# A change to a kernel

A Trainium2 kernel in raw Bass. Each change is traced through the code before it is run; then its result is given, and at the end why.

## The inputs

From the reference program:

~~~python
kernel_name = 'mk_conv_preact_d1_conv_nhwc128_34a615'
_drawn_inputs = setup_inputs
def setup_inputs(seed: int = 0):
    np.random.seed(seed)
    _w = jnp.asarray
    def _rec_inputs():
        import jax
        import jax.numpy as jnp
        _gk = jax.random.key(seed)
        x = -1.904e-05 + 0.9999 * jax.random.normal(jax.random.fold_in(_gk, 1), (8, 200, 288, 128), jnp.float32)
        return x
    x = _rec_inputs()
    def _L0_conv_setup():
        import jax, jax.numpy as jnp
        import numpy as np
        B, N, L, D, K = (8, 200, 288, 128, 128)
        key = jax.random.key(seed)
        ks = jax.random.split(key, 6)
        s = 1.0 / np.sqrt(D)
        return {'X': jax.random.normal(ks[0], (B, N, L, D), dtype=jnp.float32), 'pattern': jax.random.normal(ks[1], (K, D), dtype=jnp.float32), 'Wq': jax.random.normal(ks[2], (D, D), dtype=jnp.float32) * s, 'bq': jax.random.normal(ks[3], (D,), dtype=jnp.float32) * s, 'Wk': jax.random.normal(ks[4], (D, D), dtype=jnp.float32) * s, 'bk': jax.random.normal(ks[5], (D,), dtype=jnp.float32) * s}
    _L0_conv_all = _L0_conv_setup()
    _L0_conv_in = {k: v for k, v in _L0_conv_all.items() if k in ('pattern', 'Wq', 'bq', 'Wk', 'bk', )}
    del _L0_conv_all
    return {
        "x": x,
        "L0_conv_pattern": _L0_conv_in["pattern"],
        "L0_conv_Wq": _L0_conv_in["Wq"],
        "L0_conv_bq": _L0_conv_in["bq"],
        "L0_conv_Wk": _L0_conv_in["Wk"],
        "L0_conv_bk": _L0_conv_in["bk"],
    }
def setup_inputs(seed=0):
    import zlib
    import numpy as np
    out = dict(_drawn_inputs(seed))
    spreads = {}
    factors = {'L0_conv_bq': 4.64, 'L0_conv_bk': 8.0}
    for name, (base, spread) in spreads.items():
        noise = np.random.default_rng([zlib.crc32(name.encode()), seed]).standard_normal(out[name].shape)
        drawn = base * np.exp(spread * noise) if base else spread * noise
        out[name] = jnp.asarray(drawn.astype(out[name].dtype))
    for name, factor in factors.items():
        out[name] = (out[name] * factor).astype(out[name].dtype)
    return out
~~~

## The kernel

This version passes the check below.

~~~python
from contextlib import ExitStack
import concourse.bass as bass
from concourse import mybir
ALU = mybir.AluOpType
ACT = mybir.ActivationFunctionType
F32 = mybir.dt.float32
AX_X = mybir.AxisListType.X
P = 128
TILES = 3
GROUP_CHUNK = 3
CHUNK_T = TILES * GROUP_CHUNK
CHUNKS = 10
BODY = GROUP_CHUNK * CHUNKS
SLAB_CHUNKS = 5
SLAB_T = CHUNK_T * SLAB_CHUNKS
SLAB_BUFS = 5
RESIDENT = 4
RES_CHUNKS = RESIDENT * SLAB_CHUNKS
RES_BODIES = RES_CHUNKS // CHUNKS
NG = 32
EPS = 1e-5
XBUFS = CHUNKS
REFILL_LAG = 9
RING = 3
BANKS = 2
LOWEST = -3.0e38
LEAD = 4
def program(nc, x, pattern, Wq, bq, Wk, bk, out):
    B, H, W_, C = x.shape
    K = pattern.shape[0]
    assert C == P and K == P
    tokens = H * W_
    batch_t = tokens // P
    batch_chunks = batch_t // CHUNK_T
    bodies = batch_chunks // CHUNKS
    slabs = batch_chunks // SLAB_CHUNKS
    assert batch_t == bodies * CHUNKS * CHUNK_T and slabs == 2 * SLAB_BUFS and RES_BODIES * CHUNKS == RES_CHUNKS
    assert tokens == P * batch_t
    all_bodies = B * bodies
    CW = C // NG
    W1 = C + 1
    inv_sqrt_d = float(C) ** -0.5
    half_count = SLAB_T * CW // 2
    means = slabs * 2
    x_chunks = x.rearrange("b h w c -> (b h w c)").rearrange("(n p f) -> n p f", p=P, f=CHUNK_T * C)
    out_chunks = out.rearrange("b h w c -> (b h w c)").rearrange("(n p f) -> n p f", p=P, f=CHUNK_T * C)
    with ExitStack() as ctx:
        def sb(name, shape, dt=F32):
            return ctx.enter_context(nc.sbuf_tensor(name, shape, dt))
        def sem(name):
            return ctx.enter_context(nc.semaphore(name))
        slab = sb("slab", [P, SLAB_BUFS, SLAB_CHUNKS, CHUNK_T * C])
        x_sb = sb("x_sb", [P, XBUFS, CHUNK_T * C])
        xT_sb = sb("xT_sb", [P, RING, TILES * P])
        shift_sb = sb("shift_sb", [P, RING, TILES * K])
        top = sb("top", [P, RING, TILES])
        prob_sb = sb("prob_sb", [P, RING, TILES * P])
        y_sb = sb("y_sb", [P, RING, TILES * C])
        rsum = sb("rsum", [P, RING, TILES])
        ident = sb("ident", [P, P])
        mean_w = sb("mean_w", [P, P])
        pat_aug = sb("pat_aug", [P, W1])
        Wq_sb = sb("Wq_sb", [P, C])
        Wk_sb = sb("Wk_sb", [P, C])
        bq_sb = sb("bq_sb", [P, 1])
        bk_sb = sb("bk_sb", [P, 1])
        WkT_sb = sb("WkT_sb", [P, P])
        patT_sb = sb("patT_sb", [P, P])
        patkT_sb = sb("patkT_sb", [P, K])
        A_sb = sb("A_sb", [P, K])
        bias_c = sb("bias_c", [P, K])
        M_sb = sb("M_sb", [P, K])
        bias_sb = sb("bias_sb", [P, K])
        M_next = sb("M_next", [P, K])
        bias_next = sb("bias_next", [P, K])
        stats = sb("stats", [P, NG, slabs, 6])
        mean_sum = sb("mean_sum", [P, NG])
        dev = sb("dev", [P, NG, means])
        dev2 = sb("dev2", [P, NG, means])
        spread = sb("spread", [P, NG, means])
        spread_sum = sb("spread_sum", [P, NG])
        by_channel = sb("by_channel", [P, 2, NG, CW])
        neg_mean = sb("neg_mean", [P, 1])
        var_eps = sb("var_eps", [P, 1])
        minus_half = sb("minus_half", [P, 1])
        rstd = sb("rstd", [P, 1])
        def banks(name):
            return ctx.enter_context(nc.psum_tensor(name, [P, BANKS, 512], F32))
        xT_ps = banks("xT_ps")
        logit_ps = banks("logit_ps")
        turn_ps = banks("turn_ps")
        mix_ps = banks("mix_ps")
        x_turned = sem("x_turned")
        x_cols = sem("x_cols")
        logits_ready = sem("logits_ready")
        maxed = sem("maxed")
        shifted = sem("shifted")
        logits_turned = sem("logits_turned")
        probs = sem("probs")
        mixed = sem("mixed")
        recips = sem("recips")
        scaled = sem("scaled")
        added = sem("added")
        per_group = [x_turned, x_cols, logits_ready, maxed, shifted, logits_turned,
                     probs, mixed, recips, scaled, added]
        x_loaded = [sem(f"x_loaded{i}") for i in range(XBUFS)]
        out_stored = [sem(f"out_stored{i}") for i in range(2)]
        slab_loaded = [sem(f"slab_loaded{i}") for i in range(SLAB_BUFS)]
        slab_used = sem("slab_used")
        consts_loaded = sem("consts_loaded")
        pool_const = sem("pool_const")
        vec_const = sem("vec_const")
        set_pe = sem("set_pe")
        set_dve = sem("set_dve")
        norm_pe = sem("norm_pe")
        norm_dve = sem("norm_dve")
        norm_pool = sem("norm_pool")
        block = ctx.enter_context(nc.Block())
        def done(g):
            return g + 1 + LEAD
        def work_chunk(a):
            return batch_chunks - RES_CHUNKS + a if a < RES_CHUNKS else a - RES_CHUNKS
        def x_place(a):
            if a < RES_CHUNKS:
                return slab[:, (slabs - RESIDENT + a // SLAB_CHUNKS) % SLAB_BUFS, a % SLAB_CHUNKS, :]
            return x_sb[:, a % XBUFS, :]
        def x_columns(it, k):
            cols = slice(k % GROUP_CHUNK * TILES * C, (k % GROUP_CHUNK + 1) * TILES * C)
            return x_place(first_chunk(it) + k // GROUP_CHUNK)[:, cols]
        def first_chunk(it):
            return it * CHUNKS if isinstance(it, int) and it < RES_BODIES else RES_CHUNKS
        def slab_landed(b, j):
            return (b * (slabs // SLAB_BUFS) + j // SLAB_BUFS + 1) * 16 * SLAB_CHUNKS
        def steps(n, first, count, stages):
            for k in range(first, first + count):
                for f, lag in stages:
                    if k >= lag:
                        f(n, k - lag)
        def drain_steps(n, stages):
            for k in range(BODY, BODY + max(lag for _, lag in stages)):
                for f, lag in stages:
                    if k - lag < BODY:
                        f(n, k - lag)
        def all_batches(eng, fill, unrolled, stages, drain_stages=None):
            def first_bodies(b, unrolled, ahead):
                for it in range(unrolled):
                    steps(b * bodies + it, fill, BODY, stages(b, it, ahead))
                if unrolled < bodies - 1:
                    with eng.Fori(unrolled, bodies - 1) as it:
                        steps(b * bodies + it, fill, BODY, stages(b, it, ahead))
            steps(0, 0, fill, stages(0, 0, False))
            with eng.Fori(0, B - 1) as b:
                first_bodies(b, unrolled, True)
                steps(b * bodies + (bodies - 1), fill, BODY, stages(b, bodies - 1, True))
            first_bodies(B - 1, min(unrolled, RES_BODIES), False)
            last = stages(B - 1, bodies - 1, False)
            steps(all_bodies - 1, fill, BODY - fill, last)
            drain_steps(all_bodies - 1, drain_stages or last)
        def tile(ap, buf, t, width=P, step=P):
            return ap[:, buf, t * step:t * step + width]
        NORM_PE, NORM_DVE = 3, 13
        MEAN_AT, MOMENTS_AT, BIAS_AT = 24, 26, 29
        RSTD_AT = 22
        SPARE = TILES * K
        @block.sync
        def _(sp):
            for dst, src in ((Wk_sb[:, :], Wk), (pat_aug[:, 0:C], pattern), (Wq_sb[:, :], Wq),
                             (bq_sb[:, :], bq.rearrange("(p a) -> p a", a=1)),
                             (bk_sb[:, :], bk.rearrange("(p a) -> p a", a=1))):
                sp.dma_start(dst, src).then_inc(consts_loaded, 16)
            def load_piece(b, j, i):
                sp.dma_start(slab[:, j % SLAB_BUFS, i, :],
                             x_chunks[b * batch_chunks + (j * SLAB_CHUNKS + i)]).then_inc(slab_loaded[j % SLAB_BUFS], 16)
            def load_slab(b, j):
                for i in range(SLAB_CHUNKS):
                    load_piece(b, j, i)
            def load_again(b, i):
                sp.dma_start(x_sb[:, i % XBUFS, :], x_chunks[b * batch_chunks + i]).then_inc(x_loaded[i % XBUFS], 16)
            for j in range(SLAB_BUFS):
                load_slab(0, j)
            for j in range(SLAB_BUFS, slabs):
                sp.wait_ge(slab_used, j - SLAB_BUFS + 1)
                load_slab(0, j)
            for i in range(XBUFS):
                load_again(0, i)
            sp.wait_ge(slab_used, SLAB_BUFS + 1)
            load_slab(1, 0)
            with_work = {2: (1, 5), 3: (1, 6), 4: (1, 7), 5: (1, 8), 6: (1, 9), 7: (2, 0)}
            def wait_stored(b, a):
                sp.wait_ge(out_stored[a % 2], (b * (batch_chunks // 2) + (a // 2 + 1)) * 16)
            def refill(b, a, ahead):
                if a < RES_CHUNKS:
                    if ahead:
                        load_piece(b + 1, 1 + a // SLAB_CHUNKS, a % SLAB_CHUNKS)
                else:
                    nxt = a - RES_CHUNKS + XBUFS
                    if nxt < batch_chunks - RES_CHUNKS:
                        load_again(b, nxt)
                    elif ahead:
                        load_again(b + 1, nxt - (batch_chunks - RES_CHUNKS))
            def batch(b, ahead):
                for a in range(batch_chunks):
                    sp.wait_ge(added, done(b * (bodies * BODY) + (a * GROUP_CHUNK + GROUP_CHUNK - 1)))
                    sp.dma_start(out_chunks[b * batch_chunks + work_chunk(a)],
                                 x_place(a)).then_inc(out_stored[a % 2], 16)
                    step, j = with_work.get(a // SLAB_CHUNKS, (B, 0))
                    if step <= ahead:
                        if a % SLAB_CHUNKS == 0:
                            sp.wait_ge(slab_used, (b + step) * slabs + (j - SLAB_BUFS + 1))
                        load_piece(b + step, j, a % SLAB_CHUNKS)
                    if a > 0:
                        wait_stored(b, a - 1)
                        refill(b, a - 1, ahead)
                wait_stored(b, batch_chunks - 1)
                refill(b, batch_chunks - 1, ahead)
            with sp.Fori(0, B - 2) as b:
                batch(b, 2)
            batch(B - 2, 1)
            batch(B - 1, 0)
        @block.gpsimd
        def _(pool):
            for s in per_group:
                pool.sem_inc(s, LEAD)
            pool.memset(ident[:, :], 0.0).then_inc(pool_const, 1)
            pool.memset(mean_w[:, :], 1.0 / (P * means)).then_inc(pool_const, 1)
            pool.memset(minus_half[:, :], -0.5).then_inc(pool_const, 1)
            pool.wait_ge(pool_const, 3)
            pool.affine_select(out=ident[:, :], in_=ident[:, :], compare_op=ALU.not_equal, fill=1.0,
                               base=0, pattern=[[-1, P]], channel_multiplier=1).then_inc(pool_const, 1)
            def inverse_std(b):
                pool.wait_ge(norm_dve, b * NORM_DVE + 9)
                pool.tensor_tensor(rstd[:, :], var_eps[:, :], minus_half[:, :], ALU.pow).then_inc(norm_pool, 1)
            def body(b, it, ahead):
                n = b * bodies + it
                for k in range(BODY):
                    if ahead and k == RSTD_AT:
                        inverse_std(b + 1)
                    pool.wait_ge(scaled, done(n * BODY + k))
                    pool.tensor_tensor(x_columns(it, k), x_columns(it, k), y_sb[:, k % RING, :],
                                       ALU.add).then_inc(added, 1)
            def batch(b, ahead):
                for it in range(RES_BODIES):
                    body(b, it, False)
                with pool.Fori(RES_BODIES, bodies - 1) as it:
                    body(b, it, False)
                body(b, bodies - 1, ahead)
            inverse_std(0)
            with pool.Fori(0, B - 1) as b:
                batch(b, True)
            batch(B - 1, False)
        @block.scalar
        def _(act):
            def evacuate_x(n, k):
                g = n * BODY + k
                act.wait_ge(x_turned, done(g))
                act.wait_ge(logits_ready, done(g - RING))
                act.activation(xT_sb[:, k % RING, :], xT_ps[:, k % BANKS, 0:TILES * P],
                               ACT.Copy).then_inc(x_cols, 1)
            def exponential(n, k):
                g = n * BODY + k
                act.wait_ge(logits_turned, done(g))
                act.wait_ge(mixed, done(g - RING))
                act.activation(prob_sb[:, k % RING, :], turn_ps[:, k % BANKS, 0:TILES * P],
                               ACT.Exp).then_inc(probs, 1)
            def scale(n, k):
                g = n * BODY + k
                act.wait_ge(recips, done(g))
                act.wait_ge(added, done(g - RING))
                for t in range(TILES):
                    last = act.activation(tile(y_sb, k % RING, t), tile(mix_ps, k % BANKS, t, C, W1),
                                          ACT.Copy, scale=rsum[:, k % RING, t:t + 1])
                last.then_inc(scaled, 1)
            stages = [(evacuate_x, 0), (scale, 4), (exponential, 2)]
            all_batches(act, 4, 0, lambda b, it, ahead: stages)
        @block.vector
        def _(dve):
            dve.memset(pat_aug[:, C:W1], 1.0).then_inc(vec_const, 1)
            dve.wait_ge(set_pe, 1)
            dve.tensor_copy(WkT_sb[:, :], xT_ps[:, 0, 0:P]).then_inc(set_dve, 1)
            dve.tensor_copy(patT_sb[:, :], xT_ps[:, 0, P:2 * P]).then_inc(set_dve, 1)
            dve.wait_ge(set_pe, 2)
            dve.tensor_scalar(patkT_sb[:, :], logit_ps[:, 0, 0:K], bk_sb[:, 0:1], None, ALU.add).then_inc(set_dve, 1)
            dve.wait_ge(set_pe, 3)
            dve.tensor_scalar(A_sb[:, :], turn_ps[:, 0, 0:K], inv_sqrt_d, None, ALU.mult).then_inc(set_dve, 1)
            dve.tensor_scalar(bias_c[:, :], turn_ps[:, 0, K:2 * K], inv_sqrt_d, None, ALU.mult).then_inc(set_dve, 1)
            def slab_stats(buf, j, group):
                view = slab[:, buf].rearrange("p i (t g e) -> p (i t) g e", g=NG, e=CW)
                return dve.bn_stats(stats[:, group, j, :], view[:, :, group, :])
            RECIP_LAG = 3
            def normalisation(b):
                step = [0]
                def link(ins):
                    step[0] += 1
                    ins.then_inc(norm_dve, 1)
                    dve.wait_ge(norm_dve, b * NORM_DVE + step[0])
                def by_channels(i, s):
                    link(dve.tensor_copy(by_channel[:, i], s[:, :].unsqueeze(2).broadcast_to((P, NG, CW))))
                part = stats[:, :, :, :].rearrange("p g s (h f) -> p g (s h) f", f=3)
                def sum_of_means():
                    dve.wait_ge(slab_used, (b + 1) * slabs)
                    link(dve.tensor_reduce(mean_sum[:, :], part[:, :, :, 1], AX_X, ALU.add))
                    by_channels(0, mean_sum)
                def deviations():
                    dve.wait_ge(norm_pe, b * NORM_PE + 1)
                    mean = logit_ps[:, MEAN_AT % BANKS, SPARE:SPARE + NG].unsqueeze(2).broadcast_to((P, NG, means))
                    link(dve.tensor_tensor(dev[:, :, :], part[:, :, :, 1], mean, ALU.subtract))
                def squares():
                    link(dve.tensor_tensor(dev2[:, :, :], dev[:, :, :], dev[:, :, :], ALU.mult))
                    link(dve.scalar_tensor_tensor(out=spread[:, :, :], in0=part[:, :, :, 2],
                                                  scalar=1.0 / half_count, in1=dev2[:, :, :],
                                                  op0=ALU.mult, op1=ALU.add))
                def sum_of_squares():
                    link(dve.tensor_reduce(spread_sum[:, :], spread[:, :, :], AX_X, ALU.add))
                    by_channels(1, spread_sum)
                def moments():
                    dve.wait_ge(norm_pe, b * NORM_PE + 2)
                    got = logit_ps[:, MOMENTS_AT % BANKS, SPARE:SPARE + 2]
                    link(dve.tensor_scalar(neg_mean[:, :], got[:, 0:1], -1.0, None, ALU.mult))
                    link(dve.tensor_scalar(var_eps[:, :], got[:, 1:2], EPS, None, ALU.add))
                def scale_rows():
                    dve.wait_ge(norm_pool, b + 1)
                    link(dve.tensor_scalar(M_next[:, :], A_sb[:, :], rstd[:, 0:1], None, ALU.mult))
                def bias():
                    dve.wait_ge(norm_pe, b * NORM_PE + 3)
                    link(dve.tensor_tensor(bias_next[:, :], logit_ps[:, BIAS_AT % BANKS, SPARE:SPARE + K],
                                           bias_c[:, :], ALU.add))
                def switch():
                    link(dve.tensor_copy(M_sb[:, :], M_next[:, :]))
                return {MEAN_AT - 1: [sum_of_means], MEAN_AT: [deviations, squares],
                        MOMENTS_AT - 1: [sum_of_squares], MOMENTS_AT: [moments], BIAS_AT - 1: [scale_rows],
                        BIAS_AT: [bias, switch]}
            def switch_bias(b):
                dve.tensor_copy(bias_sb[:, :], bias_next[:, :]).then_inc(norm_dve, 1)
                dve.wait_ge(norm_dve, (b + 1) * NORM_DVE)
            def shift(n, k, between=()):
                g = n * BODY + k
                dve.wait_ge(logits_ready, done(g))
                for f in between:
                    f()
                if k >= RECIP_LAG:
                    reciprocal(n, k - RECIP_LAG)
                for t in range(TILES):
                    own = tile(logit_ps, k % BANKS, t)
                    last = dve.tensor_tensor_reduce(own, own, bias_sb[:, :], 1.0, LOWEST, ALU.add, ALU.max,
                                                    top[:, k % RING, t:t + 1])
                last.then_inc(maxed, 1)
                dve.wait_ge(maxed, done(g))
                dve.wait_ge(logits_turned, done(g - RING))
                dve.tensor_tensor(shift_sb[:, k % RING, :].rearrange("p (t k) -> p t k", t=TILES),
                                  logit_ps[:, k % BANKS, 0:TILES * K].rearrange("p (t k) -> p t k", t=TILES),
                                  top[:, k % RING, :].unsqueeze(2).broadcast_to((P, TILES, K)),
                                  ALU.subtract).then_inc(shifted, 1)
            def reciprocal(n, k):
                g = n * BODY + k
                dve.wait_ge(mixed, done(g))
                dve.wait_ge(scaled, done(g - RING))
                sums = mix_ps[:, k % BANKS, 0:TILES * W1].rearrange("p (t c) -> p t c", t=TILES)[:, :, C]
                dve.reciprocal(rsum[:, k % RING, :], sums).then_inc(recips, 1)
            stats_at = [0] + [j * GROUP_CHUNK * SLAB_CHUNKS + REFILL_LAG for j in range(1, RESIDENT)]
            even_from = RESIDENT * GROUP_CHUNK * SLAB_CHUNKS + REFILL_LAG
            stats_end = (bodies - 1) * BODY + MEAN_AT - 1 - RECIP_LAG
            stats_at += [even_from + (stats_end - even_from) * i // (slabs - RESIDENT)
                         for i in range(slabs - RESIDENT + 1)]
            def stages(b, it, ahead):
                norm = normalisation(b + 1) if ahead and it == bodies - 1 else {}
                def statistics(_, k):
                    at = it * BODY + (k - RECIP_LAG)
                    if at >= stats_end:
                        return
                    j = max(i for i in range(slabs) if stats_at[i] <= at)
                    begin, span = stats_at[j], stats_at[j + 1] - stats_at[j]
                    if at == begin:
                        dve.wait_ge(slab_loaded[j % SLAB_BUFS], slab_landed(b + 1, j))
                    for group in range((at - begin) * NG // span, (at - begin + 1) * NG // span):
                        last = slab_stats(j % SLAB_BUFS, j, group)
                        if group == NG - 1:
                            last.then_inc(slab_used, 1)
                def shift_and_norm(n, k):
                    if norm and k == BODY:
                        switch_bias(b + 1)
                    shift(n, k, norm.get(k, ()))
                return [(shift_and_norm, 0)] + ([(statistics, 0)] if ahead else [])
            with dve.Fori(0, slabs // SLAB_BUFS) as h:
                for buf in range(SLAB_BUFS):
                    dve.wait_ge(slab_loaded[buf], 16 * SLAB_CHUNKS * (h + 1))
                    for group in range(NG):
                        last = slab_stats(buf, h * SLAB_BUFS + buf, group)
                    last.then_inc(slab_used, 1)
            for fs in normalisation(0).values():
                for f in fs:
                    f()
            switch_bias(0)
            all_batches(dve, RECIP_LAG, bodies - 1, stages, [(reciprocal, RECIP_LAG)])
        @block.tensor
        def _(pe):
            pe.wait_ge(consts_loaded, 16 * 5)
            pe.wait_ge(pool_const, 4)
            pe.wait_ge(vec_const, 1)
            pe.transpose(xT_ps[:, 0, 0:P], Wk_sb[:, :], ident[:, :])
            pe.transpose(xT_ps[:, 0, P:2 * P], pat_aug[:, 0:C], ident[:, :]).then_inc(set_pe, 1)
            pe.wait_ge(set_dve, 2)
            pe.matmul(logit_ps[:, 0, 0:K], WkT_sb[:, :], patT_sb[:, :], start=True, stop=True).then_inc(set_pe, 1)
            pe.wait_ge(set_dve, 3)
            pe.matmul(turn_ps[:, 0, 0:K], Wq_sb[:, :], patkT_sb[:, :], start=True, stop=True)
            pe.matmul(turn_ps[:, 0, K:2 * K], bq_sb[:, :].broadcast_to((P, P)), patkT_sb[:, :],
                      start=True, stop=True).then_inc(set_pe, 1)
            pe.wait_ge(set_dve, 5)
            def norm_product(b, k):
                if k == MEAN_AT:
                    pe.wait_ge(norm_dve, b * NORM_DVE + 1)
                    pe.matmul(logit_ps[:, k % BANKS, SPARE:SPARE + NG], mean_w[:, :], mean_sum[:, :],
                              start=True, stop=True).then_inc(norm_pe, 1)
                if k == MOMENTS_AT:
                    pe.wait_ge(norm_dve, b * NORM_DVE + 7)
                    for i in range(2):
                        last = pe.matmul(logit_ps[:, k % BANKS, SPARE + i:SPARE + i + 1],
                                         by_channel[:, i].rearrange("p g e -> p (g e)"),
                                         mean_w[:, 0:1], start=True, stop=True)
                    last.then_inc(norm_pe, 1)
                if k == BIAS_AT:
                    pe.wait_ge(norm_dve, b * NORM_DVE + 10)
                    pe.matmul(logit_ps[:, k % BANKS, SPARE:SPARE + K], neg_mean[:, :].broadcast_to((P, P)),
                              M_next[:, :], start=True, stop=True).then_inc(norm_pe, 1)
                if k == BODY:
                    pe.wait_ge(norm_dve, b * NORM_DVE + 12)
            def turn_x(n, k, b, it):
                if k >= BODY:
                    k_next, k = k, k - BODY
                    b, it = (b + 1, 0) if isinstance(it, int) and it == bodies - 1 else (b, it + 1)
                    g = n * BODY + k_next
                else:
                    g = n * BODY + k
                if first_chunk(it) == RES_CHUNKS and k % GROUP_CHUNK == 0:
                    pe.wait_ge(x_loaded[k // GROUP_CHUNK], (b * (bodies - RES_BODIES) + (it - (RES_BODIES - 1))) * 16)
                pe.wait_ge(x_cols, done(g - BANKS))
                x_now = x_columns(it, k)
                for t in range(TILES):
                    last = pe.transpose(tile(xT_ps, k % BANKS, t), x_now[:, t * C:(t + 1) * C], ident[:, :])
                last.then_inc(x_turned, 1)
            def logits(n, k, next_batch=None):
                g = n * BODY + k
                pe.wait_ge(x_cols, done(g))
                pe.wait_ge(shifted, done(g - BANKS))
                if next_batch is not None:
                    norm_product(next_batch, k)
                for t in range(TILES):
                    last = pe.matmul(tile(logit_ps, k % BANKS, t), tile(xT_sb, k % RING, t), M_sb[:, :],
                                     start=True, stop=True)
                last.then_inc(logits_ready, 1)
            def turn_logits(n, k):
                g = n * BODY + k
                pe.wait_ge(shifted, done(g))
                pe.wait_ge(probs, done(g - BANKS))
                for t in range(TILES):
                    last = pe.transpose(tile(turn_ps, k % BANKS, t), tile(shift_sb, k % RING, t), ident[:, :])
                last.then_inc(logits_turned, 1)
            def mix(n, k):
                g = n * BODY + k
                pe.wait_ge(probs, done(g))
                pe.wait_ge(scaled, done(g - BANKS))
                for t in range(TILES):
                    last = pe.matmul(tile(mix_ps, k % BANKS, t, W1, W1), tile(prob_sb, k % RING, t), pat_aug[:, :],
                                     start=True, stop=True)
                last.then_inc(mixed, 1)
            def stages(b, it, ahead):
                carried = b + 1 if ahead and isinstance(it, int) and it == bodies - 1 else None
                return [(lambda n, k: turn_x(n, k, b, it), 0), (lambda n, k: logits(n, k, carried), 1),
                        (turn_logits, 2), (mix, 3)]
            for k in (MEAN_AT, MOMENTS_AT, BIAS_AT, BODY):
                norm_product(0, k)
            all_batches(pe, 3, RES_BODIES, stages)
_INS = ['x', 'L0_conv_pattern', 'L0_conv_Wq', 'L0_conv_bq', 'L0_conv_Wk', 'L0_conv_bk']
_OUTS = [((8, 200, 288, 128), 'float32')]
def kernel(**inputs):
    import numpy as _np
    import concourse.bacc as _bacc
    from concourse import mybir as _mybir
    from concourse.bass_utils import run_bass_kernel_spmd as _run
    nc = _bacc.Bacc("TRN2", target_bir_lowering=False, num_devices=1)
    arrays, args = {}, []
    for name in _INS:
        a = _np.ascontiguousarray(inputs[name])
        arrays[f"in_{name}_dram"] = a
        args.append(nc.dram_tensor(f"in_{name}_dram", a.shape, _mybir.dt.from_np(a.dtype), kind="ExternalInput").ap())
    for i, (shape, dtype) in enumerate(_OUTS):
        dt = _mybir.dt.from_np(_np.dtype(dtype))
        args.append(nc.dram_tensor(f"out_{i}_dram", shape, dt, kind="ExternalOutput").ap())
    program(nc, *args)
    r = _run(nc, [arrays], core_ids=[0])
    got = tuple(r.results[0][f"out_{i}_dram"] for i in range(len(_OUTS)))
    return got[0]
~~~

## The check

Each version is built for the chip and then run in the instruction-level simulator with its race detector on. The run must end, and the outputs must be finite and agree with the reference within bounds. A version can fail by a data race, a semaphore race, a deadlock, NaN or inf, wrong values, a read of memory that it has not written, or a refusal by the build. The simulator fills memory that was never written with NaN and refuses most reads of bytes that still belong to an earlier tile. The race detector takes semaphore waits and drains, with what follows from them, as order. Queue order serves between TensorE's matmuls and transposes, except in the row-tile case below; on another engine it does not order a compute instruction's write after an earlier compute instruction's read, whatever the distance. It also counts as data races, when nothing orders them, two engines on one PSUM bank and 32-partition quadrant, reads included; two matmuls from different row tiles of one tiling mode into one bank and quadrant; and two Pool instructions in which different Q7 cores both read or both write the same 16 partitions, the cores being counted from each operand's start partition. A wait on an engine's compute instruction covers its earlier compute instructions. Most reads of SBUF or PSUM bytes last written under another tensor's name are refused, padding included.

## Change 1, to the kernel above

~~~diff
--- before.py
+++ after.py
@@ -69,10 +69,8 @@
         patkT_sb = sb("patkT_sb", [P, K])
         A_sb = sb("A_sb", [P, K])
         bias_c = sb("bias_c", [P, K])
-        M_sb = sb("M_sb", [P, K])
-        bias_sb = sb("bias_sb", [P, K])
-        M_next = sb("M_next", [P, K])
-        bias_next = sb("bias_next", [P, K])
+        M_sb = sb("M_sb", [P, 2, K])
+        bias_sb = sb("bias_sb", [P, 2, K])
         stats = sb("stats", [P, NG, slabs, 6])
         mean_sum = sb("mean_sum", [P, NG])
         dev = sb("dev", [P, NG, means])
@@ -129,6 +127,8 @@
             return x_place(first_chunk(it) + k // GROUP_CHUNK)[:, cols]
         def first_chunk(it):
             return it * CHUNKS if isinstance(it, int) and it < RES_BODIES else RES_CHUNKS
+        def batch_at(b, it, k):
+            return b + 1 if k >= BODY and isinstance(it, int) and it == bodies - 1 else b
         def slab_landed(b, j):
             return (b * (slabs // SLAB_BUFS) + j // SLAB_BUFS + 1) * 16 * SLAB_CHUNKS
         def steps(n, first, count, stages):
@@ -158,9 +158,9 @@
             drain_steps(all_bodies - 1, drain_stages or last)
         def tile(ap, buf, t, width=P, step=P):
             return ap[:, buf, t * step:t * step + width]
-        NORM_PE, NORM_DVE = 3, 13
-        MEAN_AT, MOMENTS_AT, BIAS_AT = 24, 26, 29
-        RSTD_AT = 22
+        NORM_PE, NORM_DVE, NORM_POOL = 3, 9, 3
+        MEAN_AT, MOMENTS_AT, BIAS_AT = 24, 27, BODY
+        SQUARES_AT, RSTD_AT = 20, 23
         SPARE = TILES * K
         @block.sync
         def _(sp):
@@ -227,12 +227,21 @@
             pool.wait_ge(pool_const, 3)
             pool.affine_select(out=ident[:, :], in_=ident[:, :], compare_op=ALU.not_equal, fill=1.0,
                                base=0, pattern=[[-1, P]], channel_multiplier=1).then_inc(pool_const, 1)
+            def squares(b):
+                pool.wait_ge(norm_dve, b * NORM_DVE + 3)
+                pool.tensor_tensor(dev2[:, :, :], dev[:, :, :], dev[:, :, :], ALU.mult).then_inc(norm_pool, 1)
+                pool.wait_ge(norm_pool, b * NORM_POOL + 1)
+                own = stats[:, :, :, :].rearrange("p g s (h f) -> p g (s h) f", f=3)[:, :, :, 2]
+                pool.scalar_tensor_tensor(out=spread[:, :, :], in0=own, scalar=1.0 / half_count,
+                                          in1=dev2[:, :, :], op0=ALU.mult, op1=ALU.add).then_inc(norm_pool, 1)
             def inverse_std(b):
-                pool.wait_ge(norm_dve, b * NORM_DVE + 9)
+                pool.wait_ge(norm_dve, b * NORM_DVE + 7)
                 pool.tensor_tensor(rstd[:, :], var_eps[:, :], minus_half[:, :], ALU.pow).then_inc(norm_pool, 1)
             def body(b, it, ahead):
                 n = b * bodies + it
                 for k in range(BODY):
+                    if ahead and k == SQUARES_AT:
+                        squares(b + 1)
                     if ahead and k == RSTD_AT:
                         inverse_std(b + 1)
                     pool.wait_ge(scaled, done(n * BODY + k))
@@ -244,6 +253,7 @@
                 with pool.Fori(RES_BODIES, bodies - 1) as it:
                     body(b, it, False)
                 body(b, bodies - 1, ahead)
+            squares(0)
             inverse_std(0)
             with pool.Fori(0, B - 1) as b:
                 batch(b, True)
@@ -304,12 +314,8 @@
                     dve.wait_ge(norm_pe, b * NORM_PE + 1)
                     mean = logit_ps[:, MEAN_AT % BANKS, SPARE:SPARE + NG].unsqueeze(2).broadcast_to((P, NG, means))
                     link(dve.tensor_tensor(dev[:, :, :], part[:, :, :, 1], mean, ALU.subtract))
-                def squares():
-                    link(dve.tensor_tensor(dev2[:, :, :], dev[:, :, :], dev[:, :, :], ALU.mult))
-                    link(dve.scalar_tensor_tensor(out=spread[:, :, :], in0=part[:, :, :, 2],
-                                                  scalar=1.0 / half_count, in1=dev2[:, :, :],
-                                                  op0=ALU.mult, op1=ALU.add))
                 def sum_of_squares():
+                    dve.wait_ge(norm_pool, b * NORM_POOL + 2)
                     link(dve.tensor_reduce(spread_sum[:, :], spread[:, :, :], AX_X, ALU.add))
                     by_channels(1, spread_sum)
                 def moments():
@@ -318,21 +324,15 @@
                     link(dve.tensor_scalar(neg_mean[:, :], got[:, 0:1], -1.0, None, ALU.mult))
                     link(dve.tensor_scalar(var_eps[:, :], got[:, 1:2], EPS, None, ALU.add))
                 def scale_rows():
-                    dve.wait_ge(norm_pool, b + 1)
-                    link(dve.tensor_scalar(M_next[:, :], A_sb[:, :], rstd[:, 0:1], None, ALU.mult))
+                    dve.wait_ge(norm_pool, (b + 1) * NORM_POOL)
+                    link(dve.tensor_scalar(M_sb[:, b % 2, :], A_sb[:, :], rstd[:, 0:1], None, ALU.mult))
                 def bias():
                     dve.wait_ge(norm_pe, b * NORM_PE + 3)
-                    link(dve.tensor_tensor(bias_next[:, :], logit_ps[:, BIAS_AT % BANKS, SPARE:SPARE + K],
+                    link(dve.tensor_tensor(bias_sb[:, b % 2, :], logit_ps[:, BIAS_AT % BANKS, SPARE:SPARE + K],
                                            bias_c[:, :], ALU.add))
-                def switch():
-                    link(dve.tensor_copy(M_sb[:, :], M_next[:, :]))
-                return {MEAN_AT - 1: [sum_of_means], MEAN_AT: [deviations, squares],
-                        MOMENTS_AT - 1: [sum_of_squares], MOMENTS_AT: [moments], BIAS_AT - 1: [scale_rows],
-                        BIAS_AT: [bias, switch]}
-            def switch_bias(b):
-                dve.tensor_copy(bias_sb[:, :], bias_next[:, :]).then_inc(norm_dve, 1)
-                dve.wait_ge(norm_dve, (b + 1) * NORM_DVE)
-            def shift(n, k, between=()):
+                return {MEAN_AT - 2: [sum_of_means], MEAN_AT: [deviations], MOMENTS_AT - 1: [sum_of_squares],
+                        MOMENTS_AT: [moments], BIAS_AT - 1: [scale_rows], BIAS_AT: [bias]}
+            def shift(n, k, b, between=()):
                 g = n * BODY + k
                 dve.wait_ge(logits_ready, done(g))
                 for f in between:
@@ -341,7 +341,7 @@
                     reciprocal(n, k - RECIP_LAG)
                 for t in range(TILES):
                     own = tile(logit_ps, k % BANKS, t)
-                    last = dve.tensor_tensor_reduce(own, own, bias_sb[:, :], 1.0, LOWEST, ALU.add, ALU.max,
+                    last = dve.tensor_tensor_reduce(own, own, bias_sb[:, b % 2, :], 1.0, LOWEST, ALU.add, ALU.max,
                                                     top[:, k % RING, t:t + 1])
                 last.then_inc(maxed, 1)
                 dve.wait_ge(maxed, done(g))
@@ -358,7 +358,7 @@
                 dve.reciprocal(rsum[:, k % RING, :], sums).then_inc(recips, 1)
             stats_at = [0] + [j * GROUP_CHUNK * SLAB_CHUNKS + REFILL_LAG for j in range(1, RESIDENT)]
             even_from = RESIDENT * GROUP_CHUNK * SLAB_CHUNKS + REFILL_LAG
-            stats_end = (bodies - 1) * BODY + MEAN_AT - 1 - RECIP_LAG
+            stats_end = (bodies - 1) * BODY + MEAN_AT - 2 - RECIP_LAG
             stats_at += [even_from + (stats_end - even_from) * i // (slabs - RESIDENT)
                          for i in range(slabs - RESIDENT + 1)]
             def stages(b, it, ahead):
@@ -376,9 +376,7 @@
                         if group == NG - 1:
                             last.then_inc(slab_used, 1)
                 def shift_and_norm(n, k):
-                    if norm and k == BODY:
-                        switch_bias(b + 1)
-                    shift(n, k, norm.get(k, ()))
+                    shift(n, k, batch_at(b, it, k), norm.get(k, ()))
                 return [(shift_and_norm, 0)] + ([(statistics, 0)] if ahead else [])
             with dve.Fori(0, slabs // SLAB_BUFS) as h:
                 for buf in range(SLAB_BUFS):
@@ -389,7 +387,6 @@
             for fs in normalisation(0).values():
                 for f in fs:
                     f()
-            switch_bias(0)
             all_batches(dve, RECIP_LAG, bodies - 1, stages, [(reciprocal, RECIP_LAG)])
         @block.tensor
         def _(pe):
@@ -411,18 +408,16 @@
                     pe.matmul(logit_ps[:, k % BANKS, SPARE:SPARE + NG], mean_w[:, :], mean_sum[:, :],
                               start=True, stop=True).then_inc(norm_pe, 1)
                 if k == MOMENTS_AT:
-                    pe.wait_ge(norm_dve, b * NORM_DVE + 7)
+                    pe.wait_ge(norm_dve, b * NORM_DVE + 5)
                     for i in range(2):
                         last = pe.matmul(logit_ps[:, k % BANKS, SPARE + i:SPARE + i + 1],
                                          by_channel[:, i].rearrange("p g e -> p (g e)"),
                                          mean_w[:, 0:1], start=True, stop=True)
                     last.then_inc(norm_pe, 1)
                 if k == BIAS_AT:
-                    pe.wait_ge(norm_dve, b * NORM_DVE + 10)
+                    pe.wait_ge(norm_dve, b * NORM_DVE + 8)
                     pe.matmul(logit_ps[:, k % BANKS, SPARE:SPARE + K], neg_mean[:, :].broadcast_to((P, P)),
-                              M_next[:, :], start=True, stop=True).then_inc(norm_pe, 1)
-                if k == BODY:
-                    pe.wait_ge(norm_dve, b * NORM_DVE + 12)
+                              M_sb[:, b % 2, :], start=True, stop=True).then_inc(norm_pe, 1)
             def turn_x(n, k, b, it):
                 if k >= BODY:
                     k_next, k = k, k - BODY
@@ -437,14 +432,14 @@
                 for t in range(TILES):
                     last = pe.transpose(tile(xT_ps, k % BANKS, t), x_now[:, t * C:(t + 1) * C], ident[:, :])
                 last.then_inc(x_turned, 1)
-            def logits(n, k, next_batch=None):
+            def logits(n, k, b, next_batch=None):
                 g = n * BODY + k
                 pe.wait_ge(x_cols, done(g))
                 pe.wait_ge(shifted, done(g - BANKS))
                 if next_batch is not None:
                     norm_product(next_batch, k)
                 for t in range(TILES):
-                    last = pe.matmul(tile(logit_ps, k % BANKS, t), tile(xT_sb, k % RING, t), M_sb[:, :],
+                    last = pe.matmul(tile(logit_ps, k % BANKS, t), tile(xT_sb, k % RING, t), M_sb[:, b % 2, :],
                                      start=True, stop=True)
                 last.then_inc(logits_ready, 1)
             def turn_logits(n, k):
@@ -464,9 +459,9 @@
                 last.then_inc(mixed, 1)
             def stages(b, it, ahead):
                 carried = b + 1 if ahead and isinstance(it, int) and it == bodies - 1 else None
-                return [(lambda n, k: turn_x(n, k, b, it), 0), (lambda n, k: logits(n, k, carried), 1),
+                return [(lambda n, k: turn_x(n, k, b, it), 0), (lambda n, k: logits(n, k, batch_at(b, it, k), carried), 1),
                         (turn_logits, 2), (mix, 3)]
-            for k in (MEAN_AT, MOMENTS_AT, BIAS_AT, BODY):
+            for k in (MEAN_AT, MOMENTS_AT, BIAS_AT):
                 norm_product(0, k)
             all_batches(pe, 3, RES_BODIES, stages)
 _INS = ['x', 'L0_conv_pattern', 'L0_conv_Wq', 'L0_conv_bq', 'L0_conv_Wk', 'L0_conv_bk']
~~~

### Trace

1. The diff in order.
 - Buffers: `M_sb` and `bias_sb` become `[P, 2, K]`; `M_next` and `bias_next` go.
 - `batch_at(b, it, k)` is new and picks the half.
 - Constants: `NORM_DVE` 13→9, `NORM_POOL` 3, `MOMENTS_AT` 27, `BIAS_AT` = BODY = 30, `SQUARES_AT` 20, `RSTD_AT` 23.
 - Pool gains `squares` (`dev`, `dev2`, `stats`, `spread`, two `norm_pool` increments) and new wait counts.
 - DVE loses `squares`, `switch` and `switch_bias`; `scale_rows` and `bias` write the halves directly; `sum_of_means` moves to k=22 and `stats_end` drops by 1.
 - PE waits are renumbered; the `k == BODY` wait on `norm_dve` + 12 is removed; `logits` reads `M_sb[:, b % 2, :]`; the setup loop loses `BODY`.

2. Semaphore totals. DVE links are: sum 1, by_channels 2, dev 3, reduce 4, by_channels 5, neg_mean 6, var_eps 7, scale_rows 8, bias 9. That is 9 = `NORM_DVE`. Pool waits 3 and 7; PE waits 1, 5 and 8, each matching its producer. `norm_pool` goes 1, 2 (squares) and 3 (rstd); DVE waits +2 and `(b + 1) * NORM_POOL`. The counts agree.

3. Do the statistics finish before the earlier `sum_of_means`? `bodies` = 450/9/10 = 5, so `stats_end` = 120+24−2−3 = 139. At k=21 `at` is 138, the last statistics trip; at k=22 `shift_and_norm` runs first and waits on `slab_used`. Boundaries are 69, 80, 92, 104, 115, 127, 139. Slab 9 is loaded during SP chunks 30 to 34 (groups 90 to 104) and is needed at 127. SP's own waits need slab 4 used by group 90 (done at 80) and slab 5 by about 105 (done at 92). No cycle arises there.

4. Can Pool at k=20 starve DVE from reaching k=24? Pool has added through 19. DVE at 24 has done reciprocals through 20, which need scaled(17), hence added(14). PE logits(24) follows mix(21), which needs scaled(19), hence added(16). ACT evacuates 24 after scale(19). All are available. At Pool k=23, adds run through 22; DVE k=27 needs logits(27), after mix(24), which needs scaled(22) and added(19). ACT's evacuate_x(27) follows scale(22). DVE's reciprocal(23) needs scaled(20). Moments wait on `norm_dve` +5 from k=26, whose Pool squares are already past. This closes with three groups of slack.

5. Are the Pool operands legal and ordered? `dev`, `dev2`, `stats` and `spread` are SBUF, so the skill's ban on GpSimd in PSUM is respected. Every operand starts at partition 0, so each core stays on its own partitions. `dev2` is consumed after `pool.wait_ge(norm_pool, b * NORM_POOL + 1)`. `spread` is overwritten one batch later, after Pool's wait on 7, past the reduce. The next `bn_stats` into `stats` comes after DVE waited `norm_pool` +2. Ordered throughout.

6. Which half is read at the batch switch? In the last body, PE logits receives lag-adjusted k, 2 to 31; k=30 and 31 give b+1, k=29 gives b. DVE takes k=3 to 32 with the same rule. A symbolic `it` (2, 3) is never the last body. `scale_rows` writes half (b+1)%2 at k=29, whose readers are batch b−1, long retired through `logits_ready`. The loop-register form `b % 2` rests on the builder; the printed lines do not decide it.

7. Steady-state PSUM use at BIAS_AT=30. PE logits(30) waits shifted(28), writes the bias product into bank 0 columns 384 to 511, then three logits tiles into columns 0 to 383. DVE waits `logits_ready` 30 before `bias()` reads the spare columns. PE's next bank 0 use, logits(32), waits shifted(30), after that read. Bank 1 moments at 27 are guarded the same way by shifted(27) before logits(29). In the loop the new placement holds.

8. Does the prologue have the same guard? DVE runs `for fs in normalisation(0).values()` with no `logits_ready` wait. Its last link waits `norm_pe` 3, then reads
 `logit_ps[:, BIAS_AT % BANKS, SPARE:SPARE + K]`
 which is bank 30 % 2 = 0, columns 384 to 511. PE runs `norm_product(0, 30)`: wait `norm_dve` 8, bias matmul into bank 0, `norm_pe` becomes 3. It then enters `steps(0, 0, 3, ...)`.

9. PE then executes turn_x(0) (x_cols ≥ −2+1+4 = 3, met by the LEAD of 4), turn_x(1) (x_cols ≥ 4, met), and logits(0). The last waits x_cols ≥ 5 and shifted ≥ done(−2) = 3. `shifted` is met by the LEAD. `x_cols` 5 comes from ACT, which waits only x_turned(0) and logits_ready done(−3) = 2. ACT takes nothing from DVE. `carried` is None, so no `norm_product` wait occurs.

10. logits(0) therefore writes bank 0, columns 0 to 383, all four quadrants, with only `norm_dve` ≥ 8 known to PE. DVE's bias read is the instruction that raises `norm_dve` to 9, and no PE wait covers it. Does any DVE wait put its read before or after logits(0)? DVE's wait for `logits_ready` sits in `shift(0)`, later than the read. Neither direction is ordered. The removed `if k == BODY: pe.wait_ge(norm_dve, b * NORM_DVE + 12)` and the `BODY` entry in the setup loop closed exactly this: 12 was `switch`, past the bias read; moreover the old bias bank was 29 % 2 = 1. The columns are disjoint, but the Trainium skill's PSUM page says a TensorE write and a VectorE read in one bank and quadrant collide whether or not the bytes overlap.

11. Remaining places: next-batch resident x in turn_x(30) is covered by PE's wait on `norm_dve` +1 at k=24, after DVE waited on all slabs. The setup mean and moments reads precede links 5 and 8, which PE waits on. The first `bias_sb` read by `shift` follows the link wait on 9.

12. Weighing: loop counts, Pool operands and progress hold. The startup pair, DVE's bias read and PE's logits(0) in bank 0, is unordered on every schedule, even though the transposes and ACT's copy likely make it late in time. The race detector works from waits, so the forecast is a data race by PSUM bank conflict at the start of the run.

Verdict before the run: it fails with a data race (chance of passing: 7 in 100).

### Result

The version was refused by the build.

~~~text
ValueError: I-1648: Engine Pool is invalid for TensorScalarPtr instruction. Must be DVE. A scalar_tensor_tensor runs only on the Vector engine (DVE), and the compiler refuses the program. Use nc.vector.scalar_tensor_tensor
  line 483, in kernel: program(nc, *args)
  line 220, in program: @block.gpsimd
  line 256, in _: squares(0)
  line 235, in squares: pool.scalar_tensor_tensor(out=spread[:, :, :], in0=own, scalar=1.0 / half_count,
~~~

## Trying a fix

The message refuses `pool.scalar_tensor_tensor` in `squares`, reached from `squares(0)`: it is lowered to TensorScalarPtr, which must run on DVE. Change 1 moved that call to Pool, and step 5 checked only memory and order. Pool already issues `tensor_tensor`, so a scaling by a constant tile `inv_half` followed by an add keeps the work on Pool. It takes one more Pool instruction: `norm_pool` rises 4 per batch, with `spread` ready at 3, and `pool_const` reaches 5. Handing the call to DVE would undo part of the move. The refusal also hid the fault of step 10: PE's logits(0) and DVE's bias read share bank 0 unordered. PE must wait for `norm_dve` 9 after the setup products.

~~~diff
--- before.py
+++ after.py
@@ -82,4 +82,5 @@
         var_eps = sb("var_eps", [P, 1])
         minus_half = sb("minus_half", [P, 1])
+        inv_half = sb("inv_half", [P, NG])
         rstd = sb("rstd", [P, 1])
         def banks(name):
@@ -159,5 +160,5 @@
         def tile(ap, buf, t, width=P, step=P):
             return ap[:, buf, t * step:t * step + width]
-        NORM_PE, NORM_DVE, NORM_POOL = 3, 9, 3
+        NORM_PE, NORM_DVE, NORM_POOL = 3, 9, 4
         MEAN_AT, MOMENTS_AT, BIAS_AT = 24, 27, BODY
         SQUARES_AT, RSTD_AT = 20, 23
@@ -225,5 +226,6 @@
             pool.memset(mean_w[:, :], 1.0 / (P * means)).then_inc(pool_const, 1)
             pool.memset(minus_half[:, :], -0.5).then_inc(pool_const, 1)
-            pool.wait_ge(pool_const, 3)
+            pool.memset(inv_half[:, :], 1.0 / half_count).then_inc(pool_const, 1)
+            pool.wait_ge(pool_const, 4)
             pool.affine_select(out=ident[:, :], in_=ident[:, :], compare_op=ALU.not_equal, fill=1.0,
                                base=0, pattern=[[-1, P]], channel_multiplier=1).then_inc(pool_const, 1)
@@ -231,8 +233,9 @@
                 pool.wait_ge(norm_dve, b * NORM_DVE + 3)
                 pool.tensor_tensor(dev2[:, :, :], dev[:, :, :], dev[:, :, :], ALU.mult).then_inc(norm_pool, 1)
-                pool.wait_ge(norm_pool, b * NORM_POOL + 1)
                 own = stats[:, :, :, :].rearrange("p g s (h f) -> p g (s h) f", f=3)[:, :, :, 2]
-                pool.scalar_tensor_tensor(out=spread[:, :, :], in0=own, scalar=1.0 / half_count,
-                                          in1=dev2[:, :, :], op0=ALU.mult, op1=ALU.add).then_inc(norm_pool, 1)
+                pool.tensor_tensor(spread[:, :, :], own, inv_half[:, :].unsqueeze(2).broadcast_to((P, NG, means)),
+                                   ALU.mult).then_inc(norm_pool, 1)
+                pool.wait_ge(norm_pool, b * NORM_POOL + 2)
+                pool.tensor_tensor(spread[:, :, :], spread[:, :, :], dev2[:, :, :], ALU.add).then_inc(norm_pool, 1)
             def inverse_std(b):
                 pool.wait_ge(norm_dve, b * NORM_DVE + 7)
@@ -316,5 +319,5 @@
                     link(dve.tensor_tensor(dev[:, :, :], part[:, :, :, 1], mean, ALU.subtract))
                 def sum_of_squares():
-                    dve.wait_ge(norm_pool, b * NORM_POOL + 2)
+                    dve.wait_ge(norm_pool, b * NORM_POOL + 3)
                     link(dve.tensor_reduce(spread_sum[:, :], spread[:, :, :], AX_X, ALU.add))
                     by_channels(1, spread_sum)
@@ -392,5 +395,5 @@
         def _(pe):
             pe.wait_ge(consts_loaded, 16 * 5)
-            pe.wait_ge(pool_const, 4)
+            pe.wait_ge(pool_const, 5)
             pe.wait_ge(vec_const, 1)
             pe.transpose(xT_ps[:, 0, 0:P], Wk_sb[:, :], ident[:, :])
@@ -464,4 +467,5 @@
             for k in (MEAN_AT, MOMENTS_AT, BIAS_AT):
                 norm_product(0, k)
+            pe.wait_ge(norm_dve, NORM_DVE)
             all_batches(pe, 3, RES_BODIES, stages)
 _INS = ['x', 'L0_conv_pattern', 'L0_conv_Wq', 'L0_conv_bq', 'L0_conv_Wk', 'L0_conv_bk']
~~~

Pool now uses only `tensor_tensor` on these operands, and its wait on 2 orders both products before the add. DVE reduces `spread` after 3 and takes `rstd` after 4. The PE wait on 9 orders the bias read before logits(0); DVE's link 9 needs only `norm_pe` 3, so no cycle arises. The extra tile takes 128 bytes per partition. The main risk left is `b % 2` with a loop register, which the refused build had not reached. Chance of passing: 77 in 100.

The patched version passed the check.

The pass confirms that the build takes `tensor_tensor` with the broadcast `inv_half` on Pool, and `b % 2` with a loop register; the patched version was not run on a chip. The patch cures the refusal and keeps the squares on Pool, for one more Pool instruction per batch and one `memset`. By the code the PE wait closes the startup pair, but no run tested it alone. It also holds back turn_x(0) and turn_x(1); inside `logits` it would not.

## Why change 1 failed

The engine alone decides this case: an operation that the build accepts only on the Vector engine is refused on Pool, whatever its operands and waits. The rule comes from the build's message. Before the change the operation was issued as `dve.scalar_tensor_tensor(out=spread[:, :, :], ...)`, and that protected it. The startup pair follows another rule, the check's: two engines on one PSUM bank and quadrant need a wait between them.

On a chip. The build refuses this version, so no program exists and nothing reaches a chip.

The trace in hindsight. Step 5 went wrong. It asked "Are the Pool operands legal and ordered?" and answered with SBUF placement, start partitions and waits. It assumed that an instruction moved from `dve` to `pool` is accepted there. The moved line showed the doubt: no other Pool line uses `scalar_tensor_tensor`.

Steps 8 to 10 found a second fault, the bank 0 pair at startup. No run shows it, because the refusal came before any simulation, but the printed waits support it. Step 12 and the verdict were wrong to forecast this race as the result: the build refused the version first. The counts in steps 2, 3 and 9 hold for the failing version. The pass settles what step 6 left to the builder.

To carry over. When a change moves an instruction from one engine to another, check that the instruction itself is allowed on the new engine, besides its operands and waits; `scalar_tensor_tensor` runs only on DVE.
